# A change to a kernel

A Trainium2 kernel in raw Bass. Each change is traced through the code before it is run; then its result is given, and at the end why.

## The inputs

The reference program's inputs, by name, type and shape:

~~~text
L0_attn_x: float32 [2, 1024, 512]
L0_attn_wq: float32 [512, 512]
L0_attn_bq: float32 [512]
L0_attn_wk: float32 [512, 512]
L0_attn_bk: float32 [512]
L0_attn_wv: float32 [512, 512]
L0_attn_bv: float32 [512]
L0_attn_wo: float32 [512, 512]
L0_attn_bo: float32 [512]
L0_ffn_W_router: float32 [512, 8]
L0_ffn_W_gate: float32 [512, 1376]
L0_ffn_W_up: float32 [512, 1376]
L0_ffn_W_down: float32 [1376, 512]
L0_ffn_sA_gate: float32 [512, 8]
L0_ffn_sB_gate: float32 [8, 1376]
L0_ffn_sA_up: float32 [512, 8]
L0_ffn_sB_up: float32 [8, 1376]
L0_ffn_sA_down: float32 [1376, 8]
L0_ffn_sB_down: float32 [8, 512]
L0_ffn_A_gate: float32 [8, 512, 8]
L0_ffn_B_gate: float32 [8, 8, 1376]
L0_ffn_A_up: float32 [8, 512, 8]
L0_ffn_B_up: float32 [8, 8, 1376]
L0_ffn_A_down: float32 [8, 1376, 8]
L0_ffn_B_down: float32 [8, 8, 512]
L0_ffn_expert_bias: float32 [8]
~~~

## The kernel

This version passes the check below. Parts that the changes do not touch are left out, as marked.

~~~python
import math
from contextlib import ExitStack
import concourse.bass as bass
from concourse import mybir
ALU = mybir.AluOpType
ACT = mybir.ActivationFunctionType
F32 = mybir.dt.float32
F32R = mybir.dt.float32r
P = 128
BATCH, SEQ, D = 2, 1024, 512
TOK = BATCH * SEQ
KD = D // P
TILES = TOK // P
TB = SEQ // P
GT = 4
GN = GT * P
GROUPS = TOK // GN
GB = GROUPS // BATCH
HEADS, DK = 16, 32
HC = P // DK
LO = DK // 2
E, R = 8, 8
TOP_K = 2
ER = E * R
DFF = 1376
FC = -(-DFF // P)
NZ = 2 * ER + 2 * R + E
NV = D + NZ
VA = 3 * P
AUG = DK + 1
UPW = 2 * KD * P
UPB = 2 * 2 * P
UPC = UPW + UPB
DNR = ER + 2 * R
DNC = D + DNR
SH = ER
SL = ER + R
SH2 = 96
EPS_LN, EPS = 1e-5, 1e-8
RSCALE = 1.0 / R
STAGE2_LOADS = 9
WO_PART = {TILES - KD + k: k for k in range(KD)}
ROUTE_STEPS = 10
INPUTS = {
# ... lines 45 to 49 left out
def program(nc, dram, out, scr_x, scr_z, scr_att):
    ctx = ExitStack()
    with ctx:
        def sem(name):
            return ctx.enter_context(nc.semaphore(name))
        def sb(name, shape, dt=F32):
            return ctx.enter_context(nc.sbuf_tensor(name, shape, dt))
# ... lines 57 to 60 left out
        kvacc = sb("kvacc", [P, BATCH, KD, AUG])
# ... lines 62 to 66 left out
        place = [-(-nc.sbuf_base // 32) * 32]
        def at(name, shape, dt=F32):
            size = 4 * math.prod(shape[1:])
            t = nc.alloc_sbuf_tensor_at(name, shape, dt, offset=place[0])
            place[0] += -(-size // 32) * 32
            assert place[0] <= nc.sbuf_usable_end, (name, place[0])
            return t
        up_at = place[0]
        up_raw = at("up_raw", [P, FC, UPC])
        base = place[0]
        LATE = -(-2 * KD * D // UPC)
        place[0] = up_at + 4 * (FC - LATE) * UPC
# ... lines 79 to 81 left out
        place[0] = base
# ... lines 83 to 86 left out
        wq_l = at("wq_l", [P, KD, D], F32R)
        qexp = at("qexp", [P, 2, GN])
        den = qexp[:, 0, :]
        m_l_at = place[0]
        m_l = at("m_l", [P, BATCH, KD, D], F32R)
        hrow = at("hrow", [P, P], F32R)
        place[0] = m_l_at + 4 * (2 * KD * D + D)
        qf_at = place[0]
        qf = at("qf", [P, KD, GN])
        qn_h = at("qn_h", [P, KD, GN], F32R)
        qn_l = at("qn_l", [P, KD, GN], F32R)
        end_at = place[0]
        kcur = at("kcur", [P, KD, DK])
        rr = at("rr", [P, GN], F32R)
        x3r = at("x3r", [P, GT, D])
        hcol = at("hcol", [P, KD, DK])
        hcol_at = place[0] - 4 * KD * DK
        place[0] = m_l_at
        w_raw = at("w_raw", [P, 2, KD, D])
        raw_end = place[0]
        place[0] = end_at
        hmask = at("hmask", [P, HC])
        hrow_raw = at("hrow_raw", [P, P])
        bdn_raw = at("bdn_raw", [P, 2, D])
        bv_b = at("bv_b", [P, KD, DK])
        assert place[0] <= hcol_at
        place[0] = base
        wk_h = at("wk_h", [P, KD, D], F32R)
        wk_l = at("wk_l", [P, KD, D], F32R)
# ... lines 116 to 125 left out
        place[0] = raw_end
        kexp = at("kexp", [P, D])
        assert place[0] <= qf_at
        place[0] = qf_at
# ... lines 130 to 135 left out
        place[0] = stage2_at
# ... lines 137 to 163 left out
        place[0] = base
        x4 = at("x4", [P, 2, GT, 2, KD, P], F32R)
        assert place[0] <= wq_at
        up_h = at("up_h", [P, 2, UPC], F32R)
        up_l = at("up_l", [P, 2, UPW], F32R)
# ... lines 169 to 173 left out
        place[0] = max(place[0], qf_at)
# ... lines 175 to 184 left out
        bank = [ctx.enter_context(nc.psum_tensor(f"bank{i}", [P, 512], F32)) for i in range(2)]
        pair = ctx.enter_context(nc.psum_tensor("bank23", [P, 2, 512], F32))
        bank += [pair[:, 0, :], pair[:, 1, :]]
        bank += [ctx.enter_context(nc.psum_tensor(f"bank{i}", [P, 512], F32)) for i in range(4, 8)]
# ... lines 189 to 192 left out
        ps_q, ps_den, ps_exp, ps_att = [bank[0], bank[1]], bank[2], bank[2:6], [bank[6], bank[7]]
# ... lines 194 to 225 left out
        kvacc_done = sem("kvacc_done")
# ... lines 227 to 239 left out
        s2_in = sem("s2_in")
# ... lines 241 to 243 left out
        kvm_done = sem("kvm_done")
# ... lines 245 to 264 left out
        kcur_done = sem("kcur_done")
        den_ready = sem("den_ready")
# ... lines 267 to 271 left out
        qnh_done = sem("qnh_done")
        qnl_done = sem("qnl_done")
        att_ready = sem("att_ready")
        x3r_in = [sem(f"x3r_in{j}") for j in range(GT)]
        xbo_done = sem("xbo_done")
        att_done = sem("att_done")
        att_out = sem("att_out")
        x4_in = sem("x4_in")
        z4_in = sem("z4_in")
        res_in = sem("res_in")
        uph_done = sem("uph_done")
        upl_done = sem("upl_done")
        dnh_done = sem("dnh_done")
        dnl_done = sem("dnl_done")
        g_ready = sem("g_ready")
        u_ready = sem("u_ready")
        silu_done = sem("silu_done")
        h_done = sem("h_done")
        hidh_done = sem("hidh_done")
        hidl_done = sem("hidl_done")
        d_done = sem("d_done")
        wcur_done = sem("wcur_done")
        wexp_ready = sem("wexp_ready")
        wexp_done = sem("wexp_done")
        zw_done = sem("zw_done")
# ... lines 297 to 300 left out
        kvb_done = sem("kvb_done")
        bdn_done = sem("bdn_done")
        out_done = sem("out_done")
        def wait(eng, s, value):
            if not isinstance(value, int) or value > 0:
                eng.wait_ge(s, value)
        def tiles(eng, body):
            body(0, 0, 0)
            body(1, 0, 1)
            with eng.Fori(0, TILES // 2 - 3) as p:
                body(2 * p + 2, p + 1, 0)
                body(2 * p + 3, p + 1, 1)
            for t in range(TILES - 4, TILES):
                body(t, t // 2, t % 2)
        def behind(t, n):
            return not isinstance(t, int) or t >= n
        def ahead(t, n):
            return not isinstance(t, int) or t + n < TILES
        block = ctx.enter_context(nc.Block())
        @block.sync
        def _(sp):
            def load_x(t, s):
                sp.dma_start(xin[:, s, :], dram["x"][bass.ds(t * P, P), :]).then_inc(xin_in[s], 16)
            load_x(0, 0)
            sp.dma_start(ident[:], dram["ident"]).then_inc(ident_in, 16)
# ... lines 326 to 331 left out
            def x3_load(g):
                sp.dma_start(x3[:].rearrange("p t i k n -> p t (i k n)").bitcast(F32), scr_x[:, bass.ds(g * GT, GT)]
                             ).then_inc(x3_in, 16)
            def store_z(t):
                sp.wait_ge(zt_done, t + 1)
                sp.dma_start(scr_z[:, bass.ds(t, 1)], zt[:].rearrange("p (o k) n -> p o (k n)", o=1).bitcast(F32)
                             ).then_inc(scr_zd, 16)
            def stage1(t, s, more=True):
                if more:
                    sp.wait_ge(ln_done, t + 2)
                    load_x(t + 3, 1 - s)
                sp.wait_ge(xtl_done, t + 1)
                sp.dma_start(scr_x[:, bass.ds(t, 1)], xt[:, s:s + 1].rearrange("p o i k n -> p o (i k n)").bitcast(F32)
                             ).then_inc(scr_xd[s], 16)
# ... lines 346 to 353 left out
            def load_ffn(c):
                sp.dma_start(up_raw[:, bass.ds(c, 1)], dram["ffn_up"][:, bass.ds(c, 1)]).then_inc(up_in, 16)
                sp.dma_start(dn_raw[:, bass.ds(c, 1)], dram["ffn_dn"][:, bass.ds(c, 1)]).then_inc(dn_in, 16)
# ... lines 357 to 374 left out
            def x4_load(g):
                sp.dma_start(x4[:, bass.ds(g % 2, 1)].rearrange("p o t i k n -> p (o t) (i k n)").bitcast(F32),
                             scr_x[:, bass.ds(g * GT, GT)]).then_inc(x4_in, 16)
            def z4_load(g):
                sp.dma_start(z4[:].rearrange("p t k n -> p t (k n)").bitcast(F32), scr_z[:, bass.ds(g * GT, GT)]
                             ).then_inc(z4_in, 16)
            def x3r_load(t, s):
                sp.dma_start(x3r[:, s, :], dram["x"][bass.ds(t * P, P), :]).then_inc(x3r_in[s], 16)
            def att_store(g, more):
                for j in range(GT):
                    t = g * GT + j
                    sp.wait_ge(att_done, t + 1)
                    sp.dma_start(scr_att[bass.ds(t * P, P), :], x3r[:, j, :]).then_inc(att_out, 16)
                if more:
                    sp.wait_ge(att_out, 16 * GT * (g + 1))
                    for j in range(GT):
                        x3r_load((g + 1) * GT + j, j)
# ... lines 392 to 410 left out
            def res_load(g):
                sp.dma_start(res[:], scr_att[bass.ds(g * GN, GN), :].rearrange("(j p) n -> p j n", p=P)).then_inc(res_in, 16)
            def store(g):
                for j in range(GT):
                    sp.wait_ge(o_done, g * GT + j + 1)
                    sp.dma_start(out[bass.ds((g * GT + j) * P, P), :], res[:, j, :]).then_inc(out_done, 16)
# ... lines 417 to 429 left out
        def _(pool):
# ... lines 431 to 435 left out
            nc.gpsimd.memset(mhalf[:], -0.5).then_inc(vare_done, 1)
            pool.wait_ge(vare_done, 1)
            def rstd_of(t):
                pool.wait_ge(ln_stats, t + 1)
                nc.gpsimd.tensor_tensor(vare[:], mv[:, 1:2], epsln[:], ALU.add).then_inc(vare_done, 1)
                pool.wait_ge(vare_done, t + 2)
                nc.gpsimd.tensor_tensor(rstd[:], vare[:], mhalf[:], ALU.pow).then_inc(ln_rstd, 1)
            tt = nc.gpsimd.tensor_tensor
            def links(t):
                done = 0
                def link(ins):
                    nonlocal done
                    done += 1
                    ins.then_inc(route_step, 1)
                    pool.wait_ge(route_step, t * ROUTE_STEPS + done)
                return link
            def route(t):
                link = links(t)
                pool.wait_ge(rexp_done, t + 1)
                tt(rden1[:], rexp[:], one[:].to_broadcast([P, E]), ALU.add).then_inc(rden1_done, 1)
                pool.wait_ge(ahead_done, t + 1)
                link(tt(eq[:], eq[:], earlier[:], ALU.mult))
                link(tt(gt[:], gt[:], eq[:], ALU.add))
                for h in (4, 2):
                    link(tt(gt[:, :, 0:h], gt[:, :, 0:h], gt[:, :, h:2 * h], ALU.add))
                tt(rank[:], gt[:, :, 0], gt[:, :, 1], ALU.add).then_inc(rank_done, 1)
                pool.wait_ge(sel_done, t + 1)
                link(tt(ssum[:, 0:4], sel[:, 0:4], sel[:, 4:8], ALU.add))
                link(tt(ssum[:, 0:2], ssum[:, 0:2], ssum[:, 2:4], ALU.add))
                link(tt(ssum[:, 0:1], ssum[:, 0:1], ssum[:, 1:2], ALU.add))
                link(tt(ssum[:, 0:1], ssum[:, 0:1], eps[:], ALU.add))
                link(tt(ssum[:, 0:1], ssum[:, 0:1], lora_rank[:], ALU.mult))
                link(tt(ssum[:, 0:1], ssum[:, 0:1], minus[:], ALU.pow))
                tt(wtok[:, bass.ds(t, 1), :].rearrange("p o e -> p (o e)"), sel[:], ssum[:, 0:1].to_broadcast([P, E]),
                   ALU.mult).then_inc(route_done, 1)
            rstd_of(0)
            for dst, name in ((bk_b, "bk"), (eb_b, "ebias")):
                pool.dma_start(dst[:], dram[name].to_broadcast([P, dst.shape[1]])).then_inc(consts_in, 16)
            pool.dma_start(earlier[:].rearrange("p a b -> p (a b)"),
                           dram["earlier"].rearrange("o a b -> o (a b)").to_broadcast([P, E * E])).then_inc(consts_in, 16)
            pool.dma_start(bq_c[:], dram["bq"]).then_inc(consts_in, 16)
            rstd_of(1)
            with pool.Fori(0, TILES - 2) as t:
                rstd_of(t + 2)
                route(t)
            route(TILES - 2)
            route(TILES - 1)
            def key_sums(g):
                wait(pool, den_ready, g)
                sums = kvacc[:, bass.ds(g // GB, 1), :, DK:AUG].rearrange("p o k n -> p (o k) n")
                tt(kcur[:], hcol[:], sums.to_broadcast([P, KD, DK]), ALU.mult).then_inc(kcur_done, 1)
            def residual(g):
                for j in range(GT):
                    pool.wait_ge(x3r_in[j], 16 * (g + 1))
                    nc.gpsimd.tensor_tensor(x3r[:, j, :], x3r[:, j, :], bo_b[:], ALU.add).then_inc(xbo_done, 1)
            pool.wait_ge(bdn_done, 1)
            pool.wait_ge(kvacc_done, TILES // 2 + 1)
            def normalised_lo(g):
                for c in range(KD):
                    pool.wait_ge(qnh_done, g * KD + c + 1)
                    tt(qn_l[:, c, :], qf[:, c, :], qn_h[:, c, :].bitcast(F32), ALU.subtract).then_inc(qnl_done, 1)
            pool.wait_ge(s2_in, 16 * STAGE2_LOADS)
            key_sums(0)
            normalised_lo(0)
            residual(0)
            with pool.Fori(1, GROUPS) as g:
                key_sums(g)
                normalised_lo(g)
                residual(g)
        @block.scalar
        def _(act):
            def round_to(dst, src):
                return nc.scalar.activation(dst, src, ACT.Copy)
            def shared_cols(st):
                return st[:, :, 1, SH:].rearrange("p a (b c) -> p a b c", c=32)[:, :, :, 0:R]
            def tokens_hi(t, s, uses):
                act.wait_ge(xt_ready, t + 1)
                wait(act, scr_xd[s], 16 * uses)
                round_to(xt_h[:, s].rearrange("p k n -> p (k n)"), ps_xt[:]).then_inc(xth_done, 1)
            def lora_hi(t):
                act.wait_ge(zf_done, t + 1)
                round_to(zst[:, :, :, 0:ER], zf[:].unsqueeze(2).to_broadcast([P, 2, 2, ER]))
                round_to(shared_cols(zst), zs[:].unsqueeze(2).to_broadcast([P, 2, 2, R])).then_inc(zhi_done, 1)
            def lora_out(t):
                act.wait_ge(zt_ready, t + 1)
                act.wait_ge(scr_zd, 16 * (t + 1))
                round_to(zt[:].rearrange("p k n -> p (k n)"), ps_zt[:]).then_inc(zt_done, 1)
            def stage1(t, half, s):
# ... lines 524 to 526 left out
                if isinstance(t, int) and t in WO_PART:
                    k = WO_PART[t]
                    act.wait_ge(s2_in, 16 * STAGE2_LOADS)
                    round_to(wo_h[:, k], w_raw[:, 0, k]).then_inc(woh_done, 1)
                act.wait_ge(kb_done, t + 1)
                nc.scalar.activation(krelu[:], kb[:], ACT.Relu, scale=-1.0).then_inc(krelu_done, 1)
                act.wait_ge(krelu_done, t + 1)
                wait(act, kf_done, t)
                nc.scalar.activation(kexp[:], krelu[:], ACT.Exp, scale=-1.0).then_inc(kexp_done, 1)
                if ahead(t, 1) and not first:
# ... lines 537 to 558 left out
            def kvt_hi(b):
                act.wait_ge(kvt_ready, b + 1)
                wait(act, m_ready, b * KD)
                round_to(kvt_h[:].rearrange("p k n -> p (k n)"), ps_kvt[:]).then_inc(kvt_h_done, 1)
            def m_hi(b, cs):
                for c in cs:
                    act.wait_ge(m_ready, b * KD + c + 1)
                    round_to(m_h[:, b, c], ps_m[b][c][:]).then_inc(m_h_done, 1)
# ... lines 567 to 573 left out
            def queries(g, cs=range(KD)):
                for c in cs:
                    n = g * KD + c
                    act.wait_ge(q_ready, n + 1)
                    wait(act, q_done, n - 1)
                    nc.scalar.activation(qexp[:, c % 2, :], ps_q[c % 2][:], ACT.Relu, scale=-1.0,
                                         bias=nbq[:, c:c + 1]).then_inc(qrelu_done, 1)
                    act.wait_ge(qrelu_done, n + 1)
                    nc.scalar.activation(qexp[:, c % 2, :], qexp[:, c % 2, :], ACT.Exp, scale=-1.0).then_inc(qexp_done, 1)
            def normalised(g, more=True):
                act.wait_ge(rden_done, g + 1)
                round_to(rr[:], den).then_inc(rrh_done, 1)
                wait(act, att_ready, g * GT)
                for c in range(KD):
                    if c == 2 and more:
                        queries(g + 1, (0,))
                    act.wait_ge(qn_done, g * KD + c + 1)
                    round_to(qn_h[:, c, :], qf[:, c, :]).then_inc(qnh_done, 1)
            def split_up(c, s, through):
                act.wait_ge(u_ready, through + 1)
                round_to(up_h[:, s, :], up_raw[:, bass.ds(c, 1), :].rearrange("p o n -> p (o n)")).then_inc(uph_done, 1)
# ... lines 595 to 618 left out
            def split_dn(c, s, through):
                act.wait_ge(d_done, through + 1)
                round_to(dn_h[:, s, :], dn_raw[:, bass.ds(c, 1), :].rearrange("p o n -> p (o n)")).then_inc(dnh_done, 1)
            def chunk(n, c, s, first=False, last=False, before=None):
                start = isinstance(n, int) and n == 0
                if not last and not start:
                    split_up(c + 1, 1 - s, n)
                if before is not None:
                    lora_down_hi(before)
                if not start:
                    split_dn(c, s, n if first else n - 1)
                    act.wait_ge(h_done, n + 1)
                act.wait_ge(g_ready, n + 1)
                nc.scalar.activation(silu[:], ps_g[:], ACT.Silu).then_inc(silu_done, 1)
                if start:
                    act.wait_ge(att_done, TILES)
                    split_dn(c, s, 0)
                act.wait_ge(h_done, n + 2)
                round_to(hid_h[:, s, :], hf[:]).then_inc(hidh_done, 1)
                if last:
                    split_up(0, 0, n + 1)
            def lora_down_hi(g):
                act.wait_ge(zw_done, g + 1)
                round_to(zd1[0:ER, :], zw[0:ER, :])
                round_to(zd2[0:DNR, :], zw[0:DNR, :]).then_inc(zdh_done, 1)
            def weights_out(g):
                act.wait_ge(wexp_ready, g + 1)
                round_to(wexp[:], ps_t[:]).then_inc(wexp_done, 1)
            def group(g, before=None):
                n = g * FC
                chunk(n, 0, 0, first=True, before=before)
                chunk(n + 1, 1, 1)
                weights_out(g)
                with act.Fori(0, (FC - 3) // 2) as i:
                    chunk(n + 2 * i + 2, 2 * i + 2, 0)
                    chunk(n + 2 * i + 3, 2 * i + 3, 1)
                chunk(n + FC - 1, FC - 1, 0, last=True)
# ... lines 656 to 665 left out
        def _(dve):
            def sub(dst, a, b):
                return nc.vector.tensor_tensor(dst, a, b.bitcast(F32), ALU.subtract)
            def stats_of(t, s, uses):
                dve.wait_ge(xin_in[s], 16 * (uses + 1))
                nc.vector.bn_stats(stats[:], xin[:, s, :]).then_inc(bn_done, 1)
                dve.wait_ge(bn_done, t + 1)
                wait(dve, ln_done, t)
                nc.vector.memset(spare[:], 0.0)
                nc.vector.bn_aggr(mv[:], stats[:]).then_inc(ln_stats, 1)
            def normalise(t, s):
                dve.wait_ge(ln_rstd, t + 1)
                wait(dve, xt_ready, t)
                nc.vector.tensor_scalar(xn[:], xin[:, s, :], mv[:, 0:1], rstd[:], ALU.subtract, ALU.mult
                                        ).then_inc(ln_done, 1)
            def tokens_lo(t, s):
                dve.wait_ge(xth_done, t + 1)
                sub(xt_l[:, s].rearrange("p k n -> p (k n)"), ps_xt[:], xt_h[:, s].rearrange("p k n -> p (k n)")
                    ).then_inc(xtl_done, 1)
            def key_values(t, pair):
                dve.wait_ge(kv_ready, t + 1)
                acc = kvacc[:, bass.ds(pair // (TB // 2), 1)].rearrange("p o k n -> p (o k n)")
                nc.vector.tensor_tensor(acc, acc, ps_kv[:, 0:KD * AUG], ALU.add).then_inc(kvacc_done, 1)
                dve.wait_ge(kvacc_done, pair + 2)
            def stack_lo(st, zf_, zs_):
                sub(st[:, :, 0, ER:2 * ER], zf_[:], st[:, :, 0, 0:ER])
                return sub(st[:, :, 1, SL:SL + R], zs_[:], st[:, :, 1, SH:SH + R])
            def compare(t):
                dve.wait_ge(rden1_done, t + 1)
                nc.vector.reciprocal(score[:], rden1[:]).then_inc(score_done, 1)
                dve.wait_ge(score_done, 2 * t + 1)
                nc.vector.tensor_tensor(biased[:], score[:], eb_b[:], ALU.add).then_inc(score_done, 1)
                dve.wait_ge(score_done, 2 * t + 2)
                other = biased[:].unsqueeze(1).to_broadcast([P, E, E])
                own = biased[:].unsqueeze(2).to_broadcast([P, E, E])
                nc.vector.tensor_tensor(gt[:], other, own, ALU.is_gt)
                nc.vector.tensor_tensor(eq[:], other, own, ALU.is_equal).then_inc(ahead_done, 1)
            def select(t):
                dve.wait_ge(rank_done, t + 1)
                nc.vector.scalar_tensor_tensor(sel[:], rank[:], float(TOP_K), score[:], ALU.is_lt, ALU.mult
                                               ).then_inc(sel_done, 1)
            def lora_weighted(t, s):
                dve.wait_ge(route_done, t + 1)
                nc.vector.tensor_scalar(zs[:], zraw[:, s, 2 * ER:2 * ER + 2 * R].rearrange("p (a r) -> p a r", a=2),
                                        RSCALE, None, ALU.mult)
                weight = wtok[:, bass.ds(t, 1), :].unsqueeze(3).to_broadcast([P, 1, E, R])
                for a in range(2):
                    last = nc.vector.tensor_tensor(
                        zf[:, a:a + 1].rearrange("p a (e r) -> p a e r", e=E),
                        zraw[:, s, a * ER:(a + 1) * ER].rearrange("p (a e r) -> p a e r", a=1, e=E), weight, ALU.mult)
                last.then_inc(zf_done, 1)
            def lora_lo(t):
                dve.wait_ge(zf_done, t + 1)
                dve.wait_ge(zhi_done, t + 1)
                stack_lo(zst, zf, zs).then_inc(zst_done, 1)
# ... lines 721 to 754 left out
            for k in range(KD):
                dve.wait_ge(wseth_done, k + 1)
                sub(wk_l[:, k], w_raw[:, 0, k], wk_h[:, k]).then_inc(wsetl_done, 1)
                if k == 0:
                    tokens_lo(0, 0)
            stats_of(1, 1, 0)
            for k in range(KD):
                dve.wait_ge(wseth_done, KD + k + 1)
                sub(wv_l[:, k], w_raw[:, 1, k], wv_h[:, k]).then_inc(wsetl_done, 1)
                if k == 1:
                    normalise(1, 1)
            dve.wait_ge(wseth_done, 2 * KD + 1)
            sub(a_l, a_raw[:], a_h).then_inc(wsetl_done, 1)
            dve.sem_inc(kvacc_done, 1)
            dve.wait_ge(consts_in, 64)
            def heads_of(b):
                for c in range(KD):
                    nc.vector.scalar_tensor_tensor(kvb[:, c, :], bv_b[:, c, :], kvacc[:, b, c, DK:AUG],
                                                   kvacc[:, b, c, 0:DK], ALU.mult, ALU.add).then_inc(kvb_done, 1)
                dve.wait_ge(kvb_done, (b + 1) * KD)
                nc.vector.tensor_tensor(kvm[:, b].rearrange("p k (h n) -> p k h n", n=DK),
                                        kvb[:].unsqueeze(2).to_broadcast([P, KD, HC, DK]),
                                        hmask[:].unsqueeze(1).unsqueeze(3).to_broadcast([P, KD, HC, DK]), ALU.mult).then_inc(kvm_done, 1)
            nc.vector.tensor_scalar(nbq[:], bq_c[:], -1.0, None, ALU.mult).then_inc(nbq_done, 1)
            tiles(dve, stage1)
            def kvt_lo(b):
                dve.wait_ge(kvt_h_done, b + 1)
                sub(kvt_l[:].rearrange("p k n -> p (k n)"), ps_kvt[:], kvt_h[:].rearrange("p k n -> p (k n)")
                    ).then_inc(kvt_l_done, 1)
            def m_lo(b, cs):
                for c in cs:
                    dve.wait_ge(m_h_done, b * KD + c + 1)
                    sub(m_l[:, b, c], ps_m[b][c][:], m_h[:, b, c]).then_inc(m_l_done, 1)
            def queries(g, cs=range(KD)):
                for c in cs:
                    n = g * KD + c
                    dve.wait_ge(qrelu_done, n + 1)
                    wait(dve, qnl_done, n - KD + 1)
                    nc.vector.tensor_scalar(qf[:, c, :], ps_q[c % 2][:], bq_c[:, c:c + 1], 0.0, ALU.add, ALU.max
                                            ).then_inc(qmax_done, 1)
                    dve.wait_ge(qmax_done, n + 1)
                    dve.wait_ge(qexp_done, n + 1)
                    nc.vector.tensor_tensor(qf[:, c, :], qf[:, c, :], qexp[:, c % 2, :], ALU.add).then_inc(q_done, 1)
            def attention(g, js, banks=ps_att):
                for j in js:
                    t = g * GT + j
                    dve.wait_ge(att_ready, t + 1)
                    dve.wait_ge(xbo_done, t + 1)
                    nc.vector.tensor_tensor(x3r[:, j, :], x3r[:, j, :], banks[j % 2][:], ALU.add
                                            ).then_inc(att_done, 1)
            def group(g, first=False, then=None):
                if not first:
                    queries(g, (1, 2, 3))
                    attention(g - 1, (0, 1))
                if then is not None:
                    then()
                dve.wait_ge(den_ready, g + 1)
                nc.vector.tensor_scalar(den, ps_den[:], EPS, None, ALU.add).then_inc(dene_done, 1)
                dve.wait_ge(dene_done, g + 1)
                nc.vector.reciprocal(den, den).then_inc(rden_done, 1)
                dve.wait_ge(rden_done, g + 1)
                dve.wait_ge(rrh_done, g + 1)
                nc.vector.scalar_tensor_tensor(rr[:], rr[:].bitcast(F32), lomask[:], den, ALU.mult, ALU.add
                                               ).then_inc(rr_done, 1)
                if first:
                    dve.wait_ge(scr_zd, 16 * (TILES + 1))
                else:
                    attention(g - 1, (2, 3))
                def scaled(c):
                    dve.wait_ge(exp_ready, g * KD + c + 1)
                    nc.vector.tensor_tensor(qf[:, c, :], qf[:, c, :], ps_exp[c][:], ALU.mult).then_inc(qn_done, 1)
                for c in range(KD):
                    if c == 2 and first:
                        m_lo(1, (2, 3))
                    if c == 3 and then is None:
                        queries(g + 1, (0,))
                    scaled(c)
            kvt_lo(0)
            key_values(TILES - 1, TILES // 2 - 1)
            for k in range(KD):
                dve.wait_ge(wqh_done, k + 1)
                sub(wq_l[:, k], w_raw[:, 1, k], wq_h[:, k]).then_inc(wql_done, 1)
            m_lo(0, (0, 1))
            heads_of(1)
            queries(0, (0,))
            m_lo(0, (2, 3))
            compare(TILES - 1)
            select(TILES - 1)
            kvt_lo(1)
            queries(0, (1,))
            lora_weighted(TILES - 1, (TILES - 1) % 2)
            lora_lo(TILES - 1)
            dve.wait_ge(bdnh_done, 1)
            sub(bdn[0:SH2, 1], bdn_raw[0:SH2, 1], bdn[0:SH2, 1]).then_inc(bdnl_done, 1)
            queries(0, (2, 3))
            dve.wait_ge(bdn_done, 1)
            m_lo(1, (0, 1))
            group(0, first=True)
            with dve.Fori(1, GROUPS - 1) as g:
                group(g)
            def split_up(c, s, nth):
                raw = up_raw[:, bass.ds(c, 1), :].rearrange("p o n -> p (o n)")
                dve.wait_ge(uph_done, nth)
                sub(up_l[:, s, :], raw[:, 0:UPW], up_h[:, s, 0:UPW])
                for r0, r1 in ((0, ER), (SH2, P)):
                    rows = up_h[r0:r1, s, UPW:].rearrange("p (a b n) -> p a b n", a=2, b=2)[:, :, 1]
                    last = sub(rows, raw[r0:r1, UPW:].rearrange("p (a b n) -> p a b n", a=2, b=2)[:, :, 1], rows)
                last.then_inc(upl_done, 1)
            def split_dn(c, s, nth):
                dve.wait_ge(dnh_done, nth)
                sub(dn_l[:, s, :], dn_raw[:, bass.ds(c, 1), :].rearrange("p o n -> p (o n)"), dn_h[:, s, :]
                    ).then_inc(dnl_done, 1)
            def chunk(n, c, s, last=False, due=None):
                start = isinstance(n, int) and n == 0
                if not last and not start:
                    split_up(c + 1, 1 - s, n + 2)
                split_dn(c, s, n + 1)
                if due is not None:
                    due()
                dve.wait_ge(silu_done, n + 2)
                dve.wait_ge(u_ready, n + 2)
                dve.wait_ge(hidl_done, n + 1)
                nc.vector.tensor_tensor(hf[:], ps_u[:], silu[:], ALU.mult).then_inc(h_done, 1)
                dve.wait_ge(h_done, n + 2)
                dve.wait_ge(hidh_done, n + 2)
                sub(hid_l[:, s, :], hf[:], hid_h[:, s, :]).then_inc(hidl_done, 1)
                if last:
                    split_up(0, 0, n + 2)
            def weights_of(g):
                nc.vector.tensor_copy(wcur[:, :, 0:ER].rearrange("p j (e r) -> p j e r", e=E),
                                      wtok[:, bass.ds(g * GT, GT), :].unsqueeze(3).to_broadcast([P, GT, E, R])
                                      ).then_inc(wcur_done, 1)
            def lora_down_weighted(g):
                dve.wait_ge(zd_ready, g + 1)
                dve.wait_ge(wexp_done, g + 1)
                nc.vector.tensor_tensor(zw[0:DNR, :], ps_zd[0:DNR, :], wexp[0:DNR, :], ALU.mult).then_inc(zw_done, 1)
            def lora_down_lo(g):
                dve.wait_ge(zdh_done, g + 1)
                sub(zd1[ER:2 * ER, :], zw[0:ER, :], zd1[0:ER, :])
                sub(zd2[SH2:SH2 + R, :], zw[SH:SH + R, :], zd2[SH:SH + R, :]).then_inc(zdl_done, 1)
            def results(g):
                dve.wait_ge(res_in, 16 * (g + 1))
                for j in range(GT):
                    dve.wait_ge(o_ready, g * GT + j + 1)
                    nc.vector.tensor_tensor(res[:, j, :], res[:, j, :], ps_out[j][:], ALU.add).then_inc(o_done, 1)
            def late_group(g, before=None):
                n = g * FC
                if before is not None:
                    lora_down_weighted(before)
                chunk(n, 0, 0, due=None if before is None else lambda: lora_down_lo(before))
                if before is None:
                    dve.wait_ge(att_out, 16 * TILES)
                    nc.vector.memset(wcur[:, :, ER:], RSCALE)
                    nc.vector.memset(zd2[:].bitcast(F32), 0.0).then_inc(late_clear, 1)
                    dve.wait_ge(late_clear, 1)
                weights_of(g)
                chunk(n + 1, 1, 1, due=None if before is None else lambda: results(before))
                with dve.Fori(0, (FC - 3) // 2) as i:
                    chunk(n + 2 * i + 2, 2 * i + 2, 0)
                    chunk(n + 2 * i + 3, 2 * i + 3, 1)
                chunk(n + FC - 1, FC - 1, 0, last=True)
            group(GROUPS - 1, then=lambda: split_up(0, 0, 1))
            split_up(1, 1, 2)
            dve.sem_inc(h_done, 1)
            dve.sem_inc(hidl_done, 1)
            attention(GROUPS - 1, range(GT), ps_q)
            dve.wait_ge(att_done, TILES)
            late_group(0)
            with dve.Fori(1, GROUPS) as g:
                late_group(g, before=g - 1)
            lora_down_weighted(GROUPS - 1)
            lora_down_lo(GROUPS - 1)
            results(GROUPS - 1)
        @block.tensor
        def _(pe):
            def product(dst, lhs, rhs, start, stop, **kw):
                (lh, ll), (rh, rl) = lhs, rhs
                nc.tensor.matmul(dst, lh, rh, start=start, stop=False, **kw)
                nc.tensor.matmul(dst, lh, rl, start=False, stop=False, **kw)
                return nc.tensor.matmul(dst, ll, rh, start=False, stop=stop, **kw)
            def tile_of(dst, s, wh, wl, split_before=None):
                for k in range(KD):
                    if split_before is not None:
                        pe.wait_ge(wsetl_done, split_before + k + 1)
                    last = product(dst, (xt_h[:, s, k, :], xt_l[:, s, k, :]), (wh[:, k, :], wl[:, k, :]),
                                   k == 0, k == KD - 1)
                return last
            def transpose_tokens(t):
                pe.wait_ge(ln_done, t + 1)
                wait(pe, xtl_done, t)
                for k in range(KD):
                    last = nc.tensor.transpose(ps_xt[:, k * P:(k + 1) * P], xn[:, k * P:(k + 1) * P], ident[:])
                last.then_inc(xt_ready, 1)
            def keys_by_values(t, pair, s):
                pe.wait_ge(kf_done, t + 1)
                pe.wait_ge(vf_done, t + 1)
                if s == 0:
                    pe.wait_ge(kvacc_done, pair + 1)
                for c in range(KD):
                    for h in range(HC):
                        col = c * P + h * DK
                        last = nc.tensor.matmul(ps_kv[h * DK:(h + 1) * DK, c * AUG:(c + 1) * AUG],
                                                kf[:, s, col:col + DK], vf[:, s, c, h, :],
                                                start=(s == 0 and c == 0), stop=(s == 1), skip_group_check=True)
                last.then_inc(kv_ready, 1)
            def lora_transposed(t):
                pe.wait_ge(zst_done, t + 1)
                for k in range(4):
                    last = nc.tensor.transpose(ps_zt[:, k * P:(k + 1) * P], zst[:, k // 2, k % 2, :].bitcast(F32), ident[:])
                last.then_inc(zt_ready, 1)
            def stage1(t, half, s):
                first = isinstance(t, int) and t == 0
                pe.wait_ge(xtl_done, t + 1)
                wait(pe, kb_done, t)
                tile_of(ps_k[:], s, wk_h, wk_l, split_before=0 if first else None).then_inc(k_ready, 1)
                if ahead(t, 1) and not first:
                    transpose_tokens(t + 1)
                wait(pe, va_done, t)
                tile_of(ps_va, s, va_h[:, :, 0:VA], va_l[:, :, 0:VA], split_before=KD if first else None
                        ).then_inc(va_ready, 1)
                if behind(t, 2):
                    lora_transposed(t - 2)
                if first:
                    transpose_tokens(1)
                wait(pe, vf_done, t)
                if first:
                    pe.wait_ge(wsetl_done, 2 * KD + 1)
# ... lines 982 to 986 left out
            def keep_busy(dst, n):
                for _ in range(n):
                    nc.tensor.matmul(dst[:, 0:P], ident[:], ident[:], start=True, stop=True)
# ... lines 990 to 994 left out
            def kv_transposed(b):
                pe.wait_ge(kvm_done, b + 1)
                wait(pe, kvt_l_done, b)
                for c in range(KD):
                    last = nc.tensor.transpose(ps_kvt[:, c * P:(c + 1) * P], kvm[:, b, c, :], ident[:])
                last.then_inc(kvt_ready, 1)
            def m_of(b, cs):
                pe.wait_ge(kvt_l_done, b + 1)
                pe.wait_ge(wol_done, KD)
                for c in cs:
                    if b == 0:
                        wait(pe, m_l_done, c - 1)
                    product(ps_m[b][c][:], (kvt_h[:, c, :], kvt_l[:, c, :]), (wo_h[:, c, :], wo_l[:, c, :]),
                            True, True).then_inc(m_ready, 1)
            kv_transposed(0)
            keys_by_values(TILES - 1, TILES // 2 - 1, 1)
            lora_transposed(TILES - 2)
            def queries(g, cs=range(KD), first=False):
                if 0 in cs:
                    pe.wait_ge(x3_in, 16 * (g + 1))
                for c in cs:
                    wait(pe, qmax_done, g * KD + c - 1)
                    for k in range(KD):
                        if first:
                            pe.wait_ge(wql_done, k + 1)
                        cols = slice(c * P, (c + 1) * P)
                        rhs = (x3[:, :, 0, k, :], x3[:, :, 1, k, :])
                        last = product(ps_q[c % 2][:], (wq_h[:, k, cols], wq_l[:, k, cols]), rhs,
                                       k == 0, k == KD - 1)
                    last.then_inc(q_ready, 1)
            def denominators(g):
                pe.wait_ge(kcur_done, g + 1)
                wait(pe, qn_done, (g - 1) * KD + 1 if isinstance(g, int) else g * KD - KD + 1)
                pe.wait_ge(q_done, (g + 1) * KD)
                wait(pe, rden_done, g)
                for c in range(KD):
                    last = nc.tensor.matmul(ps_den[c * DK:(c + 1) * DK, :], kcur[:, c, :], qf[:, c, :], start=True, stop=True)
                last.then_inc(den_ready, 1)
            def expand(g):
                pe.wait_ge(rr_done, g + 1)
                wait(pe, qn_done, g * KD)
                for c in range(KD):
                    strip = slice(c * DK, (c + 1) * DK)
                    nc.tensor.matmul(ps_exp[c][:], hrow[strip, :], rr[strip, :], start=True, stop=True).then_inc(exp_ready, 1)
            def attention(g, js, banks=ps_att):
                pe.wait_ge(qnl_done, (g + 1) * KD)
                for j in js:
                    t = g * GT + j
                    if j >= 2:
                        pe.wait_ge(att_done, t - 1)
                    for c in range(KD):
                        rhs = [m[:, bass.ds(g // GB, 1), c, :].rearrange("p o n -> p (o n)") for m in (m_h, m_l)]
                        cols = slice(j * P, (j + 1) * P)
                        last = product(banks[j % 2][:], (qn_h[:, c, cols], qn_l[:, c, cols]), rhs, c == 0, c == KD - 1)
                    last.then_inc(att_ready, 1)
# ... lines 1050 to 1063 left out
            pe.wait_ge(hrow_done, 1)
            expand(0)
            queries(1, (0,))
            pe.wait_ge(m_l_done, BATCH * KD)
            def group3(g, more=True):
                queries(g, (1, 2, 3))
                attention(g - 1, (0, 1))
                denominators(g)
                attention(g - 1, (2, 3))
                expand(g)
                if more:
                    queries(g + 1, (0,))
            with pe.Fori(1, GROUPS - 1) as g:
                group3(g)
            def gate_or_up(g, n, s, a, first=False):
                pe.wait_ge(upl_done, n + 1)
                dst, free, ready = ((ps_g, silu_done, g_ready), (ps_u, h_done, u_ready))[a]
                if isinstance(n, int) and n == 0:
                    free, n = ((qn_done, GROUPS * KD - 1), (att_done, TILES - GT - 2))[a]
                if first:
                    pe.wait_ge(x4_in, 16 * (g + 1))
                pe.wait_ge(free, n + 1)
                for k in range(KD):
                    cols = slice((a * KD + k) * P, (a * KD + k + 1) * P)
                    rhs = [x4[:, bass.ds(g % 2, 1), :, i, k, :].rearrange("p o t n -> p (o t) n") for i in range(2)]
                    product(dst[:], (up_h[:, s, cols], up_l[:, s, cols]), rhs, k == 0, False)
                if first:
                    pe.wait_ge(z4_in, 16 * (g + 1))
                for b in range(2):
                    col = UPW + (a * 2 + b) * P
                    last = nc.tensor.matmul(dst[:], up_h[:, s, col:col + P], z4[:, :, a * 2 + b, :],
                                            start=False, stop=(b == 1))
                last.then_inc(ready, 1)
            def gate_up(g, n, s):
                gate_or_up(g, n, s, 0)
                gate_or_up(g, n, s, 1)
            def down(g, n, s, first=False, last=False):
                def lora_down(first, last):
                    for i, (h, w) in enumerate(((hid_h, dn_h), (hid_h, dn_l), (hid_l, dn_h))):
                        d = nc.tensor.matmul(ps_zd[0:DNR, :], w[:, s, D:], h[:, s, :], start=(first and i == 0),
                                             stop=(last and i == 2), skip_group_check=True)
                    return d
                pe.wait_ge(dnl_done, n + 1)
                pe.wait_ge(hidl_done, n + 2)
                if first:
                    wait(pe, o_done, g * GT)
                if last:
                    lora_down(first, last).then_inc(zd_ready, 1)
# ... lines 1112 to 1119 left out
            def weights_transposed(g):
                pe.wait_ge(wcur_done, g + 1)
                for j in range(GT):
                    last = nc.tensor.transpose(ps_t[:, j * P:(j + 1) * P], wcur[:, j, :], ident[:])
                last.then_inc(wexp_ready, 1)
            def lora_add(g):
                pe.wait_ge(zdl_done, g + 1)
                for j in range(GT):
                    cols = slice(j * P, (j + 1) * P)
                    nc.tensor.matmul(ps_out[j][:], zd1[:, cols], bdn[:, 0, :], start=False, stop=False,
                                     skip_group_check=True)
                    nc.tensor.matmul(ps_out[j][:], zd2[:, cols], bdn[:, 1, :], start=False, stop=True,
                                     skip_group_check=True).then_inc(o_ready, 1)
            def group(g, before=None):
                n = g * FC
                if before is None:
                    gate_or_up(g, n, 0, 1, first=True)
                    gate_or_up(g, n, 0, 0)
                    attention(GROUPS - 1, range(GT), ps_q)
                    pe.wait_ge(att_done, TILES)
                else:
                    gate_or_up(g, n, 0, 0, first=True)
                    gate_or_up(g, n, 0, 1)
                    lora_add(before)
                gate_or_up(g, n + 1, 1, 0)
                gate_or_up(g, n + 1, 1, 1)
                weights_transposed(g)
                down(g, n, 0, first=True)
                with pe.Fori(0, (FC - 3) // 2) as i:
                    gate_up(g, n + 2 * i + 2, 0)
                    down(g, n + 2 * i + 1, 1)
                    gate_up(g, n + 2 * i + 3, 1)
                    down(g, n + 2 * i + 2, 0)
                gate_up(g, n + FC - 1, 0)
                down(g, n + FC - 2, 1)
                down(g, n + FC - 1, 0, last=True)
# ... lines 1156 to 1161 left out
def kernel(**inputs):
# ... lines 1163 to 1168 left out
    def chunked(w):
        return np.ascontiguousarray(w.reshape(-1, P, w.shape[1]).transpose(1, 0, 2))
    def padded(w, rows, cols):
        full = np.zeros((rows, cols), f32)
        full[:w.shape[0], :w.shape[1]] = w
        return full
    def experts_in(a):
        return a.transpose(1, 0, 2).reshape(a.shape[1], ER)
    def experts_out(b):
        return b.reshape(ER, b.shape[2])
    def blocks(b, shared):
        full = np.zeros((P, 2, b.shape[1]), f32)
        full[0:ER, 0] = full[ER:2 * ER, 0] = full[0:ER, 1] = b
        full[SH:SH + R, 1] = full[SL:SL + R, 1] = full[SH2:SH2 + R, 1] = shared
        return full
# ... lines 1184 to 1218 left out
    for name, shape in INPUTS.items():
        feeds[f"in_{name}"] = np.ascontiguousarray(arrays[name])
        assert feeds[f"in_{name}"].shape == shape
        dram[name] = nc.dram_tensor(f"in_{name}", shape, F32, kind="ExternalInput").ap()
    out = nc.dram_tensor("out_0", (TOK, D), F32, kind="ExternalOutput").ap()
    scr_x = nc.dram_tensor("scr_x", (P, TILES, 2 * KD * P), F32, kind="Internal").ap()
    scr_z = nc.dram_tensor("scr_z", (P, TILES, 4 * P), F32, kind="Internal").ap()
    scr_att = nc.dram_tensor("scr_att", (TOK, D), F32, kind="Internal").ap()
# ... lines 1227 to 1230 left out
~~~

## The check

Each version is built for the chip and then run in the instruction-level simulator with its race detector on. The run must end, and the outputs must be finite and agree with the reference within bounds. A version can fail by a data race, a semaphore race, a deadlock, NaN or inf, wrong values, a read of memory that it has not written, or a refusal by the build. The simulator fills memory that was never written with NaN and refuses most reads of bytes that still belong to an earlier tile.

## Change 1, to the kernel above

~~~diff
--- before.py
+++ after.py
@@ -96,11 +96,11 @@
         qn_h = at("qn_h", [P, KD, GN], F32R)
         qn_l = at("qn_l", [P, KD, GN], F32R)
         end_at = place[0]
-        kcur = at("kcur", [P, KD, DK])
         rr = at("rr", [P, GN], F32R)
         x3r = at("x3r", [P, GT, D])
+        hcol_at = place[0]
         hcol = at("hcol", [P, KD, DK])
-        hcol_at = place[0] - 4 * KD * DK
+        kcur = at("kcur", [P, BATCH, KD, DK])
         place[0] = m_l_at
         w_raw = at("w_raw", [P, 2, KD, D])
         raw_end = place[0]
@@ -281,6 +281,7 @@
         res_in = sem("res_in")
         uph_done = sem("uph_done")
         upl_done = sem("upl_done")
+        upb_done = sem("upb_done")
         dnh_done = sem("dnh_done")
         dnl_done = sem("dnl_done")
         g_ready = sem("g_ready")
@@ -478,28 +479,25 @@
             with pool.Fori(0, TILES - 2) as t:
                 rstd_of(t + 2)
                 route(t)
+            def key_sums(b):
+                pool.wait_ge(kvacc_done, (b + 1) * TB // 2 + 1)
+                tt(kcur[:, b], hcol[:], kvacc[:, b, :, DK:AUG].to_broadcast([P, KD, DK]), ALU.mult).then_inc(kcur_done, 1)
+            pool.wait_ge(s2_in, 16 * STAGE2_LOADS)
+            key_sums(0)
             route(TILES - 2)
             route(TILES - 1)
-            def key_sums(g):
-                wait(pool, den_ready, g)
-                sums = kvacc[:, bass.ds(g // GB, 1), :, DK:AUG].rearrange("p o k n -> p (o k) n")
-                tt(kcur[:], hcol[:], sums.to_broadcast([P, KD, DK]), ALU.mult).then_inc(kcur_done, 1)
+            key_sums(1)
             def residual(g):
                 for j in range(GT):
                     pool.wait_ge(x3r_in[j], 16 * (g + 1))
                     nc.gpsimd.tensor_tensor(x3r[:, j, :], x3r[:, j, :], bo_b[:], ALU.add).then_inc(xbo_done, 1)
-            pool.wait_ge(bdn_done, 1)
-            pool.wait_ge(kvacc_done, TILES // 2 + 1)
             def normalised_lo(g):
                 for c in range(KD):
                     pool.wait_ge(qnh_done, g * KD + c + 1)
                     tt(qn_l[:, c, :], qf[:, c, :], qn_h[:, c, :].bitcast(F32), ALU.subtract).then_inc(qnl_done, 1)
-            pool.wait_ge(s2_in, 16 * STAGE2_LOADS)
-            key_sums(0)
             normalised_lo(0)
             residual(0)
             with pool.Fori(1, GROUPS) as g:
-                key_sums(g)
                 normalised_lo(g)
                 residual(g)
         @block.scalar
@@ -802,12 +800,26 @@
                     dve.wait_ge(xbo_done, t + 1)
                     nc.vector.tensor_tensor(x3r[:, j, :], x3r[:, j, :], banks[j % 2][:], ALU.add
                                             ).then_inc(att_done, 1)
-            def group(g, first=False, then=None):
+            def up_rows(c):
+                return up_raw[:, bass.ds(c, 1), :].rearrange("p o n -> p (o n)")
+            def split_up_w(c, s, nth):
+                dve.wait_ge(uph_done, nth)
+                return sub(up_l[:, s, :], up_rows(c)[:, 0:UPW], up_h[:, s, 0:UPW])
+            def split_up_b(c, s):
+                for r0, r1 in ((0, ER), (SH2, P)):
+                    rows = up_h[r0:r1, s, UPW:].rearrange("p (a b n) -> p a b n", a=2, b=2)[:, :, 1]
+                    last = sub(rows, up_rows(c)[r0:r1, UPW:].rearrange("p (a b n) -> p a b n", a=2, b=2)[:, :, 1], rows)
+                return last
+            def split_up(c, s, nth):
+                split_up_w(c, s, nth)
+                split_up_b(c, s).then_inc(upl_done, 1)
+            def group(g, first=False, last=False):
                 if not first:
                     queries(g, (1, 2, 3))
-                    attention(g - 1, (0, 1))
-                if then is not None:
-                    then()
+                    attention(g - 1, (0,))
+                    if last:
+                        split_up_w(0, 0, 1).then_inc(upl_done, 1)
+                    attention(g - 1, (1,))
                 dve.wait_ge(den_ready, g + 1)
                 nc.vector.tensor_scalar(den, ps_den[:], EPS, None, ALU.add).then_inc(dene_done, 1)
                 dve.wait_ge(dene_done, g + 1)
@@ -820,13 +832,15 @@
                     dve.wait_ge(scr_zd, 16 * (TILES + 1))
                 else:
                     attention(g - 1, (2, 3))
+                if last:
+                    split_up_b(0, 0).then_inc(upb_done, 1)
                 def scaled(c):
                     dve.wait_ge(exp_ready, g * KD + c + 1)
                     nc.vector.tensor_tensor(qf[:, c, :], qf[:, c, :], ps_exp[c][:], ALU.mult).then_inc(qn_done, 1)
                 for c in range(KD):
                     if c == 2 and first:
                         m_lo(1, (2, 3))
-                    if c == 3 and then is None:
+                    if c == 3 and not last:
                         queries(g + 1, (0,))
                     scaled(c)
             kvt_lo(0)
@@ -852,14 +866,6 @@
             group(0, first=True)
             with dve.Fori(1, GROUPS - 1) as g:
                 group(g)
-            def split_up(c, s, nth):
-                raw = up_raw[:, bass.ds(c, 1), :].rearrange("p o n -> p (o n)")
-                dve.wait_ge(uph_done, nth)
-                sub(up_l[:, s, :], raw[:, 0:UPW], up_h[:, s, 0:UPW])
-                for r0, r1 in ((0, ER), (SH2, P)):
-                    rows = up_h[r0:r1, s, UPW:].rearrange("p (a b n) -> p a b n", a=2, b=2)[:, :, 1]
-                    last = sub(rows, raw[r0:r1, UPW:].rearrange("p (a b n) -> p a b n", a=2, b=2)[:, :, 1], rows)
-                last.then_inc(upl_done, 1)
             def split_dn(c, s, nth):
                 dve.wait_ge(dnh_done, nth)
                 sub(dn_l[:, s, :], dn_raw[:, bass.ds(c, 1), :].rearrange("p o n -> p (o n)"), dn_h[:, s, :]
@@ -913,7 +919,7 @@
                     chunk(n + 2 * i + 2, 2 * i + 2, 0)
                     chunk(n + 2 * i + 3, 2 * i + 3, 1)
                 chunk(n + FC - 1, FC - 1, 0, last=True)
-            group(GROUPS - 1, then=lambda: split_up(0, 0, 1))
+            group(GROUPS - 1, last=True)
             split_up(1, 1, 2)
             dve.sem_inc(h_done, 1)
             dve.sem_inc(hidl_done, 1)
@@ -1023,12 +1029,12 @@
                                        k == 0, k == KD - 1)
                     last.then_inc(q_ready, 1)
             def denominators(g):
-                pe.wait_ge(kcur_done, g + 1)
+                pe.wait_ge(kcur_done, g // GB + 1)
                 wait(pe, qn_done, (g - 1) * KD + 1 if isinstance(g, int) else g * KD - KD + 1)
                 pe.wait_ge(q_done, (g + 1) * KD)
                 wait(pe, rden_done, g)
                 for c in range(KD):
-                    last = nc.tensor.matmul(ps_den[c * DK:(c + 1) * DK, :], kcur[:, c, :], qf[:, c, :], start=True, stop=True)
+                    last = nc.tensor.matmul(ps_den[c * DK:(c + 1) * DK, :], kcur[:, g // GB, c, :], qf[:, c, :], start=True, stop=True)
                 last.then_inc(den_ready, 1)
             def expand(g):
                 pe.wait_ge(rr_done, g + 1)
@@ -1073,7 +1079,7 @@
                 expand(g)
                 if more:
                     queries(g + 1, (0,))
-            with pe.Fori(1, GROUPS - 1) as g:
+            for g in range(1, GROUPS - 1):
                 group3(g)
             def gate_or_up(g, n, s, a, first=False):
                 pe.wait_ge(upl_done, n + 1)
@@ -1089,6 +1095,7 @@
                     product(dst[:], (up_h[:, s, cols], up_l[:, s, cols]), rhs, k == 0, False)
                 if first:
                     pe.wait_ge(z4_in, 16 * (g + 1))
+                    pe.wait_ge(upb_done, 1)
                 for b in range(2):
                     col = UPW + (a * 2 + b) * P
                     last = nc.tensor.matmul(dst[:], up_h[:, s, col:col + P], z4[:, :, a * 2 + b, :],
~~~

### Trace

1. Hunks in order.
   - Layout: `kcur` grows to `[P, BATCH, KD, DK]` and moves behind `hcol`. `rr`, `x3r` and `hcol` each start 512 bytes lower, and `hcol_at` is taken directly.
   - New semaphore `upb_done`.
   - Pool: `key_sums` runs once per batch. The waits on `bdn_done`, `den_ready` and the separate `kvacc_done` wait go.
   - DVE: `split_up` is cut into `split_up_w` and `split_up_b`, moved up, and interleaved in the last `group`; `then` becomes `last`. The old `split_up` is removed.
   - PE: `denominators` indexes `kcur` by batch, `group3` is unrolled in Python, and `gate_or_up` with `first` waits for `upb_done`.

2. Layout in bytes from `end_at`. After: `rr` 0..2048, `x3r` 2048..10240, `hcol` 10240..10752, `kcur` 10752..11776. Before, `hcol` was 10752..11264, which was the end. Staging is `hmask` 0..32, `hrow_raw` 32..544, `bdn_raw` 544..4640, `bv_b` 4640..5152, so `assert place[0] <= hcol_at` holds: 5152 against 10240. Growth is 512 bytes. The region's absolute total cannot be formed because lines 79 to 86 are left out.

3. Does `rr`, now at 0, hit `hmask` while it is read? DVE reads `hmask` in `heads_of`. The printed `heads_of(1)` precedes `group(0)`, and the first `kvt_lo(0)` needs batch 0's heads even earlier. `rr` is written by ACT after `act.wait_ge(rden_done, g + 1)`, which DVE raises only after `dve.wait_ge(bdn_done, 1)` and `den`. The multiply that reads `hmask` increments `kvm_done`, PE's transpose waits for that, and `kvt_lo(1)` waits for the result on DVE before `group(0)`. The order is by completion. `hrow_raw` already shared 512..544 with the old `rr`; its reader is not printed. `bdn_raw` is read on DVE before `bdnl_done`; the increment of `bdn_done` is not printed.

4. `x3r` at 2048 touches only `bdn_raw` and `bv_b`, the two staging buffers it touched at 2560. Its first load is left out, so its gate cannot be read; no additional staging buffer comes under it.

5. Can `kcur` be written over live bytes? `kcur[:, 0]` occupies 10752..11264, exactly the old `hcol`, and is written after `pool.wait_ge(s2_in, 16 * STAGE2_LOADS)`. `kcur[:, 1]` occupies 11264..11776 and is written after `kvacc_done` reaches 9 and after `route(15)`. The new `hcol` range was the tail of `x3r[:, 3]`. Which stage-1 buffers, if any, lie in these ranges is on left-out lines 116 to 163. The printed staging ends at 5152, so it is clear.

6. Count of `kvacc_done`. DVE raises it once with `dve.sem_inc(kvacc_done, 1)`, then once per pair, so pair p leaves p + 2. `(b + 1) * TB // 2 + 1` with TB = 8 gives 5 for b = 0 and 9 for b = 1. Pairs 0..3 go to `kvacc[:, 0]` and pairs 4..7 to `kvacc[:, 1]`. At 5 batch 0 is final, and later DVE adds write the other batch's bytes. Exact.

7. Does `key_sums(0)` before `route(14)` make a cycle through `s2_in`? ACT waits `s2_in` for the same full count in `stage1` at t = 12, since `WO_PART` maps 12..15. `route(14)` needs `rexp_done` 15. Part of stage1 is left out, but the loads cannot depend on later ACT tiles without already blocking ACT at tile 12. By t = 12 the loads must therefore be able to finish on work that does not need `route(14)`. `key_sums(1)` stands behind `route(15)`: DVE runs `key_values(TILES - 1, ...)` before `compare(TILES - 1)`, and its PE feeder needs nothing from Pool's `key_sums(1)`. No cycle appears.

8. Shapes: `kvacc[:, b, :, DK:AUG]` is [128, 4, 1], broadcast to [128, 4, 32], and `hcol` and `kcur[:, b]` match. All are in SBUF, legal for GpSimd. Each core works on its own 16 partitions, and the two inputs come from DMA and DVE, both waited for, so the Trainium skill's (GPSIMD Engine Reference) warning about Pool instructions reading another core's partitions does not apply.

9. Removed waits. `den_ready` protected the rewriting of `kcur`; now each half is written once. `bdn_done` protected `kcur` over staging; `kcur` has left that range. `normalised_lo(0)` still follows `qnh_done`, which descends from DVE's `qn_done`, behind `dve.wait_ge(bdn_done, 1)`. `residual` follows `x3r_in`. The `kvacc_done` value 9 is still waited for in `key_sums(1)`.

10. PE `denominators`: GROUPS = 4, GB = 2, so g = 0, 1 wait for `kcur_done` 1 and g = 2, 3 wait for 2. Pool raises it twice. `kcur[:, g // GB, c, :]` needs an integer, and `for g in range(1, GROUPS - 1)` supplies 1 and 2. The calls for 0 and 3 are left out; the old `isinstance(g, int)` arm shows integers were expected. The `qn_done` wait is 1 for g = 1 and 5 for g = 2, equal to the register form `g * KD - KD + 1`. Other waits (`q_done` 8, 12; `att_done` t - 1) take the same values unrolled.

11. `split_up_w(0, 0, 1)` now sits between `attention(2, (0,))` and `attention(2, (1,))`. Could `uph_done` 1 need att_done for j = 1? ACT's initial split is left out. It was already needed before DVE's denominator, so it cannot rest on anything after that; a gate on the single `att_done` step to 10 is not visible. `up_l[:, 0]` may overlay the end of `wq_l`. DVE has by then finished `queries(3, (1, 2, 3))`, which waited for `qrelu_done`, itself after `q_ready` from PE's last read of those weights.

12. Can PE read the half-split LoRA columns? `upl_done` becomes 1 after the weight part only. PE's main products read `up_h[:, s, cols]` with columns below `UPW` = 1024, and `up_l`. `split_up_b` writes columns 1024 and above, disjoint bytes. Before the two matmuls from column `UPW`, PE executes `pe.wait_ge(upb_done, 1)` in the first call, which is `gate_or_up(g, n, 0, 1, first=True)`. The second call follows on PE behind that wait.

13. Next rounds: `split_up(1, 1, 2)` raises `upl_done` to 2 on its last piece, so n + 1 = 2 gets complete data. The wrapper keeps one increment per chunk, and groups 1..3 find `upb_done` already 1 while their full `split_up` gates `upl_done`. ACT's refill of slot 0 waits for `u_ready`, which in group 0 is beyond the up read only; it also stands behind ACT's wait for `g_ready`, beyond the gate read. `up_raw` chunk 0 is not in the LATE = 3 tail chunks that share space.

14. Deadlock check in the last group: DVE runs `attention(2, (2, 3))` and then `split_up_b` without a wait. PE's `attention(2)` and `expand(3)` need nothing from `upb_done`, and gate/up comes afterwards on PE. `queries(g + 1, (0,))` is skipped under `last`, as under `then`. `split_up` is defined ahead of all its callers.

15. Weighing: no printed line leads to a fault. The riskiest new access is the LoRA read of `up_h` after the early `upl_done`, closed by `pe.wait_ge(upb_done, 1)`. Remaining doubt lies in unseen buffers beside the moved `hcol` and `kcur`, and in the unseen gate of the first ACT split. The forecast is that the version passes.

Verdict before the run: it passes the check (chance of passing: 80 in 100).

### Result

The version passed the check. It also gave the right result on a Trainium2 chip.

## Why change 1 passed

A near version failed with a data race:

~~~text
RaceCondition: Single-core race (core 0)
WRITE(kcur_62) without proper synchronization with prior op READ(hmask_67) which is DVE instruction #283, but this WRITE is only synchronized with DVE instructions through #276.
Prior Instruction I-1624 : DVE TensorTensor wait:S[kvb_done]>=4 out=[dt.float32@kvm_82_set:[[1024, 128], [1, 512]]] in=[dt.float32@kvb_set:[[128, 128], [32, 4], [0, 4], [1, 32]], dt.float32@hmask_67_set:[[4, 128], [0, 4], [1, 4], [0, 32]]] op=AluOpType.mult  update:S[kvm_done]++1
[cut]
~~~

From that version to this one:

~~~diff
--- before.py
+++ after.py
@@ -97,9 +97,9 @@
         qn_l = at("qn_l", [P, KD, GN], F32R)
         end_at = place[0]
-        kcur = at("kcur", [P, BATCH, KD, DK])
         rr = at("rr", [P, GN], F32R)
         x3r = at("x3r", [P, GT, D])
+        hcol_at = place[0]
         hcol = at("hcol", [P, KD, DK])
-        hcol_at = place[0] - 4 * KD * DK
+        kcur = at("kcur", [P, BATCH, KD, DK])
         place[0] = m_l_at
         w_raw = at("w_raw", [P, 2, KD, D])
~~~

The change removes `pool.wait_ge(bdn_done, 1)` and moves `key_sums(0)` ahead of `route(TILES - 2)`. Pool then writes `kcur[:, 0]` once `s2_in` is full and `kvacc_done` is 5. The call of `heads_of(0)` is not printed, but it needs batch 0's finished sums and so follows the add that raises `kvacc_done` to 5. That wait cannot cover its read of `hmask`, and by the message none of Pool's other waits up to there does, those in `route` included.

In the near version `kcur` is the first tile after `end_at`, at bytes 0..1024, over `hmask` at 0..32. The message names `WRITE(kcur_62)` against `READ(hmask_67)`, synchronized through DVE #276 while the read is #283. The read waits for `kvb_done` 4, which is `heads_of(0)`; the write is `key_sums(0)`, because only `key_sums` writes `kcur` and only `kcur[:, 0]`, at bytes 0..512, covers `hmask`.

The passing version declares `kcur` after `hcol`. It lies at 10752..11776, while staging ends at 5152, and `assert place[0] <= hcol_at` compares that with 10240. `rr` now covers `hmask`, but it is written after `rden_done`, long after that read.

The first kernel also had `kcur` over `hmask`. There `key_sums(0)` stood behind `route(TILES - 1)`, the `bdn_done` wait and `kvacc_done` 9. The increment of `bdn_done` is not printed.

The rule comes from the message and the code's offsets: a write over another tile's bytes must be ordered after that tile's last read of those bytes. The near version on a chip: not run.

The trace in hindsight. Step 2 decided the outcome with its offsets, together with step 9, "`kcur` has left that range". Those two close the fault that the near version shows. Step 15 ranked the `upb_done` read as the riskiest access instead; the near run points at the layout.

Step 5 rested on left-out lines 116 to 163, step 7 on the hidden part of stage1, step 10 on unprinted calls for groups 0 and 3, and step 11 on the hidden first ACT split and a guess that `up_l` "may overlay" `wq_l`. The pass settles, for the simulator, that these places hold no race or deadlock it detects; the separate chip run gave the right result.

To carry over. When a write is moved earlier or loses a wait, list every tile that shares its bytes and find the order against each one's last read of those bytes. If none remains, check by offsets that the buffer has left those bytes.
